# A change to a kernel

A Trainium2 kernel in raw Bass. Each change is traced through the code before it is run; then its result is given, and at the end why.

## The inputs

The reference program's inputs, by name, type and shape:

~~~text
x: float32 [8, 512, 256]
cond_256: float32 [8, 64]
L0_cond_q_right: float32 [4, 64]
L0_cond_spectral_gate: float32 [1, 1, 1, 64]
L0_ffn_W_in: float32 [256, 256]
L0_ffn_b_in: float32 [256]
L0_ffn_W_gate: float32 [256, 8]
L0_ffn_b_gate: float32 [8]
L0_ffn_W1: float32 [8, 256, 1024]
L0_ffn_b1: float32 [8, 1024]
L0_ffn_W2: float32 [8, 1024, 256]
L0_ffn_b2: float32 [8, 256]
L0_ffn_W_out: float32 [256, 256]
L0_ffn_b_out: float32 [256]
~~~

## The kernel

This version passes the check below. Parts that the changes do not touch are left out, as marked.

~~~python
import concourse.bass as bass
from concourse import mybir
from contextlib import ExitStack
def moe_program(nc, x, cond, q_right, gate, W_in, b_in, W_gate, b_gate, W1, b1, W2, b2, W_out, b_out, out):
    f32, f16, bf16, i32 = mybir.dt.float32, mybir.dt.float16, mybir.dt.bfloat16, mybir.dt.int32
    ALU, ACT, AX = mybir.AluOpType, mybir.ActivationFunctionType, mybir.AxisListType
    P = 128
    N, D = x.shape
    E, _, F = W1.shape
    KD, KF = D // P, F // P
    NT = N // P
    K = 2
    TS = 256
    H = TS // P
    NTILE = (K * N + E * (TS - 1)) // TS
    NA = NTILE * H
    CH = D // 4
    NCOND = cond.shape[0]
    XG = 4
    NG = NT // XG
    NP = NT // 2
    LG = 2
    LQ4 = 4
    LT = NT // LG
    zbuf = nc.dram_tensor("z_by_token", (N, 2 * D), f16, kind="Internal").ap()
    ybuf = nc.dram_tensor("y_by_choice", (K * N + NTILE * TS, D), f32, kind="Internal").ap()
    ctx = ExitStack()
    with ctx:
        def sb(name, shape, dt):
            return ctx.enter_context(nc.sbuf_tensor(name, shape, dt))
        def sem(name):
            return ctx.enter_context(nc.semaphore(name))
        bank = [ctx.enter_context(nc.psum_tensor(f"bank{i}", [P, 512], f32)) for i in range(8)]
        FB = [bank[i] for i in (0, 1, 6, 7)]
        XB = [bank[i] for i in (2, 3)]
        YB = [bank[i] for i in (4, 5)]
        LB = [bank[i] for i in (6, 7)]
        LASTB = [bank[i] for i in (4, 3)]
        NB4 = bank[4]
        TB = [bank[i] for i in (2, 3)]
        ZB = [bank[i] for i in (0, 1, 4, 5)]
        w1s = sb("w1s", [P, E, 2, KD, F], f16)
        w2s = sb("w2s", [P, E, 2, KF, D], f16)
        ident = sb("ident", [P, P], f32)
        ident16 = sb("ident16", [P, P], f16)
        ones = sb("ones", [P, P], f32)
        ones16 = sb("ones16", [P, P], f16)
        ones3 = sb("ones3", [3, P], bf16)
        before = sb("before", [P, P], f16)
        mask = sb("mask", [P, CH], f32)
        iota_row = sb("iota_row", [P, P], f32)
        iota_e = sb("iota_e", [P, E], f32)
        t16 = sb("t16", [P, NT], f16)
        iota16 = sb("iota16", [P, P, 2], f16)
        widx = sb("widx", [P, K, 2], f32)
        dhalf = sb("dhalf", [P, 2 * K, NA], f32)
        dsum = sb("dsum", [P, NA], f32)
        pad_row = sb("pad_row", [P, NA], f32)
        scan_keep = sb("scan_keep", [P, E, NT], f32)
        qsrc = sb("qsrc", [P, 4 + NCOND + 1], f32)
        wgr = sb("wgr", [P, KD, E], f32)
        brow = sb("brow", [E * KF + KD, P], f32)
        bgr = sb("bgr", [1, E], f32)
        b2b = sb("b2b", [P, E, D], f32)
        boutb = sb("boutb", [P, D], f32)
        wout = sb("wout", [P, KD, D], f32)
        sgn = sb("sgn", [P, 6, 4], f32)
        lq = sb("lq", [P, 2, 4], f32)
        rq = sb("rq", [P, 4, 4], f32)
        coef = sb("coef", [P, 2, 4], f32)
        ctmp = sb("ctmp", [P, 2, 4, 4], f32)
        nrm = sb("nrm", [P, 9, 2], f32)
        qsq = sb("qsq", [P, 16], f32)
        wg = sb("wg", [P, KD, P // LQ4], f32)
        bT = sb("bT", [P, E * KF + KD], f32)
        bg = sb("bg", [P, E], f32)
        front1 = w1s[:, 1:E].bitcast(f32).rearrange("p e l k f -> p (e l k f)")
        front2 = w2s[:, 1:E].bitcast(f32).rearrange("p e l k f -> p (e l k f)")
        def cut1(at, n, pattern, **sizes):
            return front1[:, at:at + n].rearrange(pattern, **sizes)
        def cut2(at, n, pattern, **sizes):
            return front2[:, at:at + n].rearrange(pattern, **sizes)
# ... lines 83 to 94 left out
        TE = NT * E
# ... lines 96 to 145 left out
        RAW = KD * F
# ... lines 147 to 152 left out
        RG = (3 * KF + 2 * KD) * TS
        gx = region[:, RG:RG + 2 * H * D].bitcast(f16).rearrange("p (s h d) -> p s h d", s=2, h=H)
        ysb = region[:, RG + 2 * H * D:RG + 4 * H * D].rearrange("p (s h d) -> p s h d", s=2, h=H)
        RR = RG + 4 * H * D
# ... lines 157 to 161 left out
        CT = 2
        NS = NT // CT
        SF = CT * K * D
        fin1 = w1s[:, 1:E].bitcast(f32).rearrange("p e l k f -> p (e l k f)")
        fin2 = w2s[:, 1:E].bitcast(f32).rearrange("p e l k f -> p (e l k f)")
        NF1 = (E - 1) * KD * F // SF
        def pairs(i):
            at = fin1[:, i * SF:(i + 1) * SF] if i < NF1 else fin2[:, (i - NF1) * SF:(i - NF1 + 1) * SF]
            return at.rearrange("p (t k d) -> p t k d", t=CT, k=K)
        ztok, y1r = (fin2[:, (NS - NF1 + i) * SF:(NS - NF1 + i + 1) * SF].rearrange(
            "p (s t d) -> p s t d", s=2, t=CT) for i in range(2))
        zt = fin2[:, (NS - NF1 + 2) * SF:(NS - NF1 + 3) * SF].rearrange("p (s t k c) -> p s t k c", s=2, t=CT, k=KD)
        XC = NT // 4
        xres = [region[:, RR:RR + XC * D], region[:, RR + XC * D:RR + 2 * XC * D],
                w1s[:, 0].bitcast(f32).rearrange("p l k f -> p (l k f)"),
                w2s[:, 0].bitcast(f32).rearrange("p l k f -> p (l k f)")]
        def residual(i):
            c, q = divmod(i, XC // CT)
            return xres[c][:, q * CT * D:(q + 1) * CT * D].rearrange("p (t d) -> p t d", t=CT)
        s_q, s_win, s_small, s_late = sem("q_loaded"), sem("win_loaded"), sem("small_loaded"), sem("late_loaded")
        s_gt = sem("gate_loaded")
# ... lines 183 to 201 left out
        s_wg = sem("gate_copied")
        s_xtp = sem("x_transposed")
        s_xt = sem("xt_copied")
        s_lgp, s_lgc, s_lgt = sem("logits_product"), sem("logits_copied"), sem("logits_transposed")
        s_zpr, s_zc, s_zsq = sem("z_product"), sem("z_copied"), sem("z_squared")
        s_zst = [sem(f"z_stored{i}") for i in range(4)]
        s_ml = sem("logits_less_max")
        s_exp = sem("exp_ready")
        s_m = sem("choices_ready")
        s_rank = sem("ranks_product")
        s_ord = sem("expert_order_ready")
        s_oh = sem("column_onehots_ready")
        s_ohu = sem("row_onehots_ready")
        s_ohp = sem("onehots_multiplied")
        s_te = sem("tile_ranks_ready")
        s_idx = sem("slot_map_ready")
        s_zn = sem("z_norm_ready")
        s_zt1, s_zt2 = sem("z_norm_transposed"), sem("z_norm_top_ready")
        s_zm = sem("z_norm_max_product")
        s_sq1, s_sq2 = sem("w1_squared"), sem("w2_squared")
        s_sp, s_s = sem("norms_summed"), sem("powers_ready")
        s_wh, s_wl = sem("weights_high"), sem("weights_low")
        s_bsq = sem("b1_squared")
        s_xmx, s_xm1 = sem("x_max_ready"), sem("x_max_transposed")
        s_xm2, s_xm3 = sem("x_top_ready"), sem("x_top_spread")
        s_wsq = sem("weff_squared")
        s_sx = sem("z_scale_ready")
        s_zlo = sem("z_split")
        s_ho = sem("exponents_ready")
        s_tab = sem("tables_ready")
        s_rte = sem("shares_ready")
        s_g = [sem(f"rows_gathered{i}") for i in range(2)]
        s_xd = [sem(f"rows_turned{i}") for i in range(2)]
        s_f = [sem(f"first_rows_gathered{i}") for i in range(H)]
        s_r0p = sem("first_rows_transposed")
        s_r0h, s_r0l = sem("first_rows_high"), sem("first_rows_low")
        s_mp = sem("mid_product")
        s_mf = sem("mid_relu")
        s_mh, s_mq = sem("mid_high"), sem("mid_split")
        s_yp, s_ys = sem("y_product"), sem("y_ready")
        s_sc = [sem(f"rows_scattered{i}") for i in range(2)]
        s_yi = [sem(f"pairs_loaded{i}") for i in range(NS)]
        s_y1 = sem("first_choice_scaled")
        s_z = sem("choices_mixed")
        s_zp = sem("mix_transposed")
        s_zt = sem("mix_copied")
        s_op = sem("out_product")
        s_xb = sem("x_plus_bias")
        s_o = sem("out_ready")
        s_xf = [sem(f"residual_loaded{i}") for i in range(4)]
        s_st = sem("out_stored")
        block = ctx.enter_context(nc.Block())
        x_t = x.rearrange("(t p) d -> p t d", p=P)
        out_t = out.rearrange("(t p) d -> p t d", p=P)
        z_t = zbuf.rearrange("(t p) d -> p t d", p=P)
        y_t = ybuf[0:K * N, :].rearrange("(t p k) d -> p t k d", p=P, k=K)
        def quarter(j, i):
            if i < 2:
                return raw1[:, i, :], w1s[:, j, 0, i, :], w1s[:, j, 1, i, :], s12[:, j, 0:1].bitcast(f32)
            k = slice((i - 2) * KF // 2, (i - 1) * KF // 2)
            return tuple(a.rearrange("p k d -> p (k d)") for a in (raw2[:, k], w2s[:, j, 0, k], w2s[:, j, 1, k])
                         ) + (s12[:, j, 1:2].bitcast(f32),)
        def later(i, n):
            return not isinstance(i, int) or i >= n
        GT = NT * P * K // TS // E
        def tiles(eng, step):
            for a in range(GT):
                step(a, a % 2, 0, a)
            with eng.Fori(1, E - 1) as g:
                for t in range(GT):
                    step(g * GT + t, t % 2, g, t)
            for a in range((E - 1) * GT, NTILE):
                step(a, a % 2, a // GT, a % GT)
        def combine(step):
            for i in range(NS):
                step(i, i % 2)
        XB0 = 30
        def load_channels(eng, half):
            rows = slice(half * CH, (half + 1) * CH)
            with nc.allow_non_contiguous_dma(reason="a few hundred words, one per channel"):
                eng.dma_start(qsrc[rows, 4:4 + NCOND], cond.rearrange("c q -> q c")).then_inc(s_q, 16)
                eng.dma_start(qsrc[rows, 0:4], q_right.rearrange("c q -> q c")).then_inc(s_q, 16)
        def load_gate(eng, half):
            rows = slice(half * CH, (half + 1) * CH)
            with nc.allow_non_contiguous_dma(reason="one word per channel"):
                eng.dma_start(qsrc[rows, 4 + NCOND:5 + NCOND], gate.rearrange("c q -> q c")).then_inc(s_gt, 16)
        @block.sync
        def _(sp):
            load_channels(sp, 0)
            sp.dma_start(winr[:], W_in.rearrange("(k p) n -> p k n", p=P)).then_inc(s_win, 16)
            for g in range(NG):
                sp.dma_start(xin[:, g * XG:(g + 1) * XG], x_t[:, g * XG:(g + 1) * XG, :]).then_inc(s_x[g], 16)
            sp.dma_start(wout[:], W_out.rearrange("(k p) n -> p k n", p=P)).then_inc(s_late, 16)
            sp.dma_start(boutb[:], b_out.partition_broadcast(P)).then_inc(s_late, 16)
            def load_w1(j):
                e = sp.value_load(order_i[0:1, j:j + 1], min_val=0, max_val=E - 1)
                if j:
                    sp.wait_ge(s_wl, 4 * j - 2)
                sp.dma_start(raw1[:], W1[bass.ds(e, 1)].rearrange("e (k p) f -> p (e k) f", p=P)).then_inc(s_w1, 16)
            def load_w2(j):
                e = sp.value_load(order_i[0:1, j:j + 1], min_val=0, max_val=E - 1)
                if j:
                    sp.wait_ge(s_wl, 4 * j)
                sp.dma_start(raw2[:], W2[bass.ds(e, 1)].rearrange("e (k p) f -> p (e k) f", p=P)).then_inc(s_w2, 16)
                sp.dma_start(b2b[:, j, :], b2[bass.ds(e, 1), :].rearrange("e d -> (e d)").partition_broadcast(P)
                             ).then_inc(s_w2, 16)
            def turn(a):
                sp.wait_ge(s_g[a % 2], 16 * H * ((a + 1) // 2))
                if a >= 2:
                    sp.wait_ge(s_mp, 4 * (a - 1))
                for h in range(H):
                    sp.dma_start(xsr[:, a % 2, :, h * P:(h + 1) * P], gx[:, a % 2, h, :], transpose=True
                                 ).then_inc(s_xd[a % 2], 16)
            def load_residual():
                sp.wait_ge(s_wl, 4 * E)
                sp.wait_ge(s_yp, N // TS + 1)
                for c in range(4):
                    sp.dma_start(xres[c].rearrange("p (t d) -> p t d", t=XC), x_t[:, c * XC:(c + 1) * XC, :]
                                 ).then_inc(s_xf[c], 16)
            def store_z(i):
                sp.wait_ge(s_zlo, i + 1)
                sp.dma_start(z_t[:, 2 * i:2 * i + 2, :], zst[:, i % 4].rearrange("p t l d -> p t (l d)")
                             ).then_inc(s_zst[i % 4], 16)
            for i in range(2):
                store_z(i)
            sp.wait_ge(s_ord, 1)
            load_w1(0)
            load_w2(0)
            for i in range(2, NP):
                store_z(i)
            sp.wait_ge(s_f[H - 1], 16)
            load_w1(1)
            turn(1)
            load_w2(1)
            for a in range(NTILE):
                if a + 2 < NTILE:
                    turn(a + 2)
                j = a // GT + 2
                if a % GT == 1 and j < E:
                    load_w1(j)
                if a % GT == 2 and j < E:
                    load_w2(j)
                if a == XB0 - 3:
                    load_residual()
            sp.wait_ge(s_sc[0], 16 * H * ((NTILE + 1) // 2))
            sp.wait_ge(s_sc[1], 16 * H * (NTILE // 2))
            for i in range(NS):
                sp.dma_start(pairs(i), y_t[:, i * CT:(i + 1) * CT]).then_inc(s_yi[i], 16)
            sp.wait_ge(s_st, 16 * NS)
        @block.gpsimd
        def _(pool):
            chain = [0]
            def link(ins):
                chain[0] += 1
                ins.then_inc(s_pc, 1)
                pool.wait_ge(s_pc, chain[0])
            g = nc.gpsimd
            link(g.memset(ident[:], 0.0))
            g.affine_select(out=ident[:], in_=ident[:], compare_op=ALU.not_equal, fill=1.0, base=0,
                            pattern=[[-1, P]], channel_multiplier=1).then_inc(s_id, 1)
            pool.wait_ge(s_id, 1)
            link(g.memset(mask[:], 0.0))
            link(g.affine_select(out=mask[:], in_=mask[:], compare_op=ALU.not_equal, fill=1.0, base=0,
                                 pattern=[[-1, CH]], channel_multiplier=1))
            g.affine_select(out=mask[:], in_=mask[:], compare_op=ALU.not_equal, fill=1.0, base=-CH,
                            pattern=[[-1, CH]], channel_multiplier=1).then_inc(s_mask, 1)
            link(g.memset(before[:], -1.0))
            link(g.affine_select(out=before[:], in_=before[:], compare_op=ALU.is_ge, fill=0.0, base=0,
                                 pattern=[[-1, P]], channel_multiplier=1))
            g.tensor_copy(ident16[:], ident[:])
            g.memset(ones[:], 1.0)
            g.memset(ones16[:], 1.0)
            g.memset(ones3[:], 1.0)
            g.memset(wg[:], 0.0)
            g.iota(iota_row[:], [[1, P]], base=0, channel_multiplier=0, allow_small_or_imprecise_dtypes=True)
            g.iota(iota_e[:], [[1, E]], base=-E, channel_multiplier=0, allow_small_or_imprecise_dtypes=True)
            g.iota(t16[:], [[0, 2], [P, NT // 2]], base=1, channel_multiplier=1, allow_small_or_imprecise_dtypes=True)
            g.iota(iota16[:], [[1, P], [0, 2]], base=0, channel_multiplier=0, allow_small_or_imprecise_dtypes=True)
            g.iota(widx[:], [[1, K], [K * N // 2, 2]], base=0, channel_multiplier=0,
                   allow_small_or_imprecise_dtypes=True)
            g.iota(pad_row[:], [[P, NA]], base=K * N + 2, channel_multiplier=1,
                   allow_small_or_imprecise_dtypes=True)
            link(g.memset(scan_keep[:], 1.0))
            g.memset(scan_keep[:, :, 0:1], 0.0).then_inc(s_const, 1)
            pool.wait_ge(s_b3f, 16)
            for q in range(3):
                link(g.tensor_copy(b3r[:, q, :], b3f[:, q, :]))
                if q < 2:
                    link(g.tensor_tensor(b3f[:, q + 1, :], b3f[:, q, :], b3r[:, q, :], ALU.subtract))
            link(g.tensor_scalar(bpc[:, 0, :], b3r[:, 0, :], ident[0:3, 0:1], None, ALU.mult))
            for q in range(1, 3):
# ... lines 393 to 403 left out
                link(g.tensor_scalar(low, u, hbr[:, 1, j:j + 1], 0.0, ALU.subtract, ALU.max))
                link(g.tensor_scalar(k2, low, hbr[:, 2, j:j + 1], -1.0, ALU.subtract, ALU.mult))
                link(g.tensor_scalar(k3, h12[:, j, 0:1], k2, hzf[:, 1:2], ALU.add, ALU.add))
                link(g.tensor_scalar(k4, h12[:, j, 1:2], k2, 127.0 - 77.0, ALU.subtract, ALU.add))
                link(g.tensor_scalar(k5, k2, 127.0, None, ALU.add))
                link(g.tensor_scalar(cbits[:, :, 0, j:j + 1], kk[:, 3:6, j:j + 1], 1.0, 254.0, ALU.max, ALU.min))
                link(g.tensor_scalar(cbits[:, :, 1, j:j + 1], cbits[:, :, 0, j:j + 1], float(1 << 23), None,
                                     ALU.mult))
                g.tensor_tensor(b1p[:, j, :], bT[:, 0:E * KF].rearrange("p (e c) -> p e c", e=E)[
                    :, bass.ds(e, 1), :].rearrange("p e c -> p (e c)"),
                    cbits[:, 2, 1, j:j + 1].bitcast(f32).to_broadcast([P, KF]), ALU.mult).then_inc(s_tab, 1)
            def gather(a):
                for h in range(H):
                    at = src[:, 1, a * H + h:a * H + h + 1]
                    g.indirect_dma_start(out=gx[:, a % 2, h, :], out_offset=None, in_=zbuf,
                                         in_offset=bass.IndirectOffsetOnAxis(ap=at, axis=0)
                                         ).then_inc(s_g[a % 2] if a else s_f[h], 16)
            def scatter(a):
                for h in range(H):
                    pool.wait_ge(s_ys, a + 1 + h * (a == NTILE - 1))
                    at = dst[:, a * H + h:a * H + h + 1]
                    g.indirect_dma_start(out=ybuf, out_offset=bass.IndirectOffsetOnAxis(ap=at, axis=0),
                                         in_=ysb[:, a % 2, h, :], in_offset=None).then_inc(s_sc[a % 2], 16)
            pool.wait_ge(s_idx, 1)
            for q in range(4):
                pool.wait_ge(s_zst[q], 16 * (NT // 8))
            gather(0)
            pool.wait_ge(s_ho, 1)
            table(0)
            gather(1)
            for a in range(NTILE):
                if a + 2 < NTILE:
                    if a == 0:
                        pool.wait_ge(s_r0p, 1)
                    else:
                        pool.wait_ge(s_xd[a % 2], 16 * H * ((a + 1) // 2))
                    gather(a + 2)
                if a % GT == 2 and a // GT + 1 < E:
                    table(a // GT + 1)
                if a:
                    scatter(a - 1)
            scatter(NTILE - 1)
            for i in range(NS):
                pool.wait_ge(s_o, i + 1)
                pool.dma_start(out_t[:, i * CT:(i + 1) * CT, :], residual(i)).then_inc(s_st, 16)
        @block.scalar
        def _(act):
            s = nc.scalar
            load_channels(act, 1)
            act.dma_start(brow[0:E * KF, :], b1.rearrange("e (c p) -> (e c) p", p=P)).then_inc(s_brow, 16)
            act.dma_start(brow[E * KF:E * KF + KD, :], b_in.rearrange("(k p) -> k p", p=P)).then_inc(s_brow, 16)
            for half in range(2):
                load_gate(act, half)
            act.dma_start(wgr[:], W_gate.rearrange("(k p) n -> p k n", p=P)).then_inc(s_small, 16)
            act.dma_start(bgr[:], b_gate.rearrange("(a e) -> a e", a=1)).then_inc(s_small, 16)
            act.dma_start(b3f[:, 0, :], b_in.partition_broadcast(3)).then_inc(s_b3f, 16)
            act.wait_ge(s_n2, 1)
            s.activation(nrm[:, 1, :], nrm[:, 0, :], ACT.Sqrt).then_inc(s_root, 1)
            s.activation(nrm[:, 8, :], nrm[:, 0, :], ACT.Exp, scale=0.0)
            def copy_xt(i):
                act.wait_ge(s_xtp, i + 1)
                s.activation(xt_sb[:, i].rearrange("p t k c -> p (t k c)"), TB[i % 2][:], ACT.Copy
                             ).then_inc(s_xt, 1)
            def exp(g):
                act.wait_ge(s_ml, g + 1)
                t = slice(g * LT, (g + 1) * LT)
                s.activation(ex[:, t], dl[:, t], ACT.Exp).then_inc(s_exp, 1)
            def z_out(i):
                act.wait_ge(s_zpr, i + 1)
                if i >= 4:
                    act.wait_ge(s_zst[i % 4], 16 * (i // 4))
                s.activation(zst[:, i % 4, :, 0, :], ZB[i % 4][:].rearrange("p (t d) -> p t d", t=2), ACT.Copy,
                             scale=sx[:, 0:1].bitcast(f32)).then_inc(s_zc, 1)
            def z_squares(i):
                act.wait_ge(s_zc, i + 1)
                if i:
                    act.wait_ge(s_zsq, i)
                s.activation(zj[:].rearrange("p (t d) -> p t d", t=2), zst[:, i % 4, :, 0, :], ACT.Square,
                             accum_out=zss[:, i:i + 1]).then_inc(s_zsq, 1)
            def w1_squares(j):
                act.wait_ge(s_w1, 16 * (j + 1))
                s.activation(w1s[:, j, 0].rearrange("p k f -> p (k f)"), raw1.rearrange("p k f -> p (k f)"),
                             ACT.Square, accum_out=wss[:, 0:1]).then_inc(s_sq1, 1)
            def w2_squares(j):
                act.wait_ge(s_w2, 32 * (j + 1))
                s.activation(w2s[:, j, 0].rearrange("p k f -> p (k f)"), raw2.rearrange("p k f -> p (k f)"),
                             ACT.Square, accum_out=wss[:, 1:2]).then_inc(s_sq2, 1)
            def piece(j, i):
                act.wait_ge(s_s, j + 1)
                raw, high, _, scale = quarter(j, i)
                s.activation(high, raw, ACT.Copy, scale=scale).then_inc(s_wh, 1)
            def copy_logits(g):
                act.wait_ge(s_lgp, g + 1)
                s.activation(lgt[:, g], LB[g][:], ACT.Copy).then_inc(s_lgc, 1)
# ... lines 498 to 517 left out
                if i == 6:
                    w1_squares(0)
                if i == 8:
                    w2_squares(0)
                if 12 < i < 15:
                    piece(0, i - 13)
            for i in range(2, 4):
                piece(0, i)
            act.wait_ge(s_te, 1)
            act.wait_ge(s_ho, 1)
            act.wait_ge(s_r0p, 1)
            s.activation(xsr[:, 0, 0:KD].rearrange("p m t -> p (m t)"), XB[0][:].bitcast(f16)[:, 0:KD * TS], ACT.Copy
                         ).then_inc(s_r0h, 1)
            def tile(a, par, j):
                r = act.value_load(tile_e[0:1, a:a + 1], min_val=0, max_val=E - 1)
                if a % GT == 0 and j < E:
                    act.wait_ge(s_tab, j + 1)
                for b in range(4):
                    act.wait_ge(s_mp, a * 4 + (b + 1))
                    if a:
                        act.wait_ge(s_mq, a * 4 + (b - 3))
                    for c in range(2):
                        f = 2 * b + c
                        m = s.activation(midf[:, b, c * TS:(c + 1) * TS], FB[b][:, c * TS:(c + 1) * TS], ACT.Relu,
                                         bias=b1p[:, bass.ds(r, 1), f:f + 1].rearrange("p e c -> p (e c)"),
                                         scale=cbits[:, 0, 1, bass.ds(r, 1)].bitcast(f32))
                    m.then_inc(s_mf, 1)
                if j + 1 < E:
                    if a % GT == 0:
                        w1_squares(j + 1)
                        w2_squares(j + 1)
                    if 0 < a % GT < 3:
                        for i in range(2):
                            piece(j + 1, 2 * (a % GT - 1) + i)
            for a in range(NTILE):
                tile(a, a % 2, a // GT)
            def copy_mix(i, par):
                act.wait_ge(s_zp, i + 1)
                if i >= 2:
                    act.wait_ge(s_op, i - 1)
                s.activation(zt[:, par].rearrange("p t k c -> p (t k c)"), bank[par][:], ACT.Copy).then_inc(s_zt, 1)
            def scale_first(i, par):
                act.wait_ge(s_yi[i], 16)
                act.wait_ge(s_rte, 1)
                if i >= 2:
                    act.wait_ge(s_z, (i - 1) * CT)
                for t in range(CT):
                    s.activation(y1r[:, par, t, :], pairs(i)[:, t, 0, :], ACT.Copy,
                                 scale=route[:, 0, i * CT + t:i * CT + t + 1]).then_inc(s_y1, 1)
                if i >= 1:
                    copy_mix(i - 1, 1 - par)
            combine(scale_first)
            copy_mix(NS - 1, (NS - 1) % 2)
        @block.vector
        def _(dve):
            v = nc.vector
            chain = [0]
            def link(ins):
                chain[0] += 1
                ins.then_inc(s_dc, 1)
                dve.wait_ge(s_dc, chain[0])
            def bc(ap, shape):
                return ap.to_broadcast(shape)
            link(v.memset(sgn[:], 1.0))
            flat = sgn[:].rearrange("p r m -> p (r m)")
            for at, n in ((1, 3), (7, 1), (9, 1), (14, 1)):
                v.memset(flat[:, at:at + n], -1.0)
            for rows, at, n in ((slice(0, CH), 17, 3), (slice(0, CH), 23, 1), (slice(CH, P), 18, 1),
                                (slice(CH, P), 21, 1)):
                last = v.memset(flat[rows, at:at + n], -1.0)
            link(last)
            dve.wait_ge(s_q, 16 * 4)
            def row(first, rows, r):
                t = qsrc[rows, first:first + 4].rearrange("p (c d) -> p c d", d=2)
                return t[:, ::(-1 if r & 2 else 1), ::(-1 if r & 1 else 1)]
            for half in range(2):
                rows = slice(half * CH, (half + 1) * CH)
                for k in range(2):
                    v.tensor_copy(lq[rows, k, :].rearrange("p (c d) -> p c d", d=2), row(4, rows, 2 * k + half))
            for j in range(4):
                last = v.tensor_copy(rq[:, j, :].rearrange("p (c d) -> p c d", d=2), row(0, slice(0, P), j))
            last.then_inc(s_lr, 1)
            dve.wait_ge(s_lr, 1)
            v.tensor_tensor(rq[:], rq[:], sgn[:, 0:4, :], ALU.mult)
            link(v.tensor_tensor(lq[:], lq[:], sgn[:, 4:6, :], ALU.mult))
            link(v.tensor_tensor(ctmp[:], bc(lq[:].unsqueeze(2), [P, 2, 4, 4]), bc(rq[:].unsqueeze(1), [P, 2, 4, 4]),
                                 ALU.mult))
            link(v.tensor_reduce(coef[:], ctmp[:], AX.X, ALU.add))
            dve.wait_ge(s_mask, 1)
            v.tensor_tensor(rt.rearrange("p k (i c) -> p (k i) c", i=4), bc(mask[:].unsqueeze(1), [P, 8, CH]),
# ... lines 608 to 613 left out
            def x_max(g):
                dve.wait_ge(s_x[g], 16)
                v.tensor_reduce(xmax[:, g:g + 1], xin[:, g * XG:(g + 1) * XG].rearrange("p t d -> p (t d)"), AX.X,
                                ALU.max, apply_absolute_value=True).then_inc(s_xmx, 1)
# ... lines 618 to 646 left out
            def powers(j, at):
                dve.wait_ge(s_sp, j + 1)
                link(v.tensor_copy(wn[:, j], at))
                link(v.tensor_scalar(hw[:, j], wn[:, j].bitcast(i32), 24, None, ALU.logical_shift_right))
                link(v.tensor_scalar(hk[:, j], hw[:, j], -1.0, 204.0, ALU.mult, ALU.add))
                v.tensor_scalar(s12[:, j], hk[:, j], 23, None, ALU.logical_shift_left).then_inc(s_s, 1)
                dve.wait_ge(s_s, j + 1)
            def piece(j, i):
                raw, high, low, scale = quarter(j, i)
                dve.wait_ge(s_wh, 4 * j + i + 1)
                v.scalar_tensor_tensor(low, raw, scale, high, ALU.mult, ALU.subtract).then_inc(s_wl, 1)
            def x_top():
                dve.wait_ge(s_xm1, 1)
                v.tensor_reduce(xtop[:], bank[5][0:1, 0:P], AX.X, ALU.max).then_inc(s_xm2, 1)
            def z_scale():
                dve.wait_ge(s_xm3, 1)
                v.tensor_copy(sqo[:, 1:1 + E], bank[5][:, 256:256 + E])
                link(v.tensor_scalar(zbd[:, 0:1], bank[5][:, 192:193], 2.0 * D, None, ALU.mult))
                link(v.tensor_tensor(zbd[:, 1:2], zbd[:, 0:1], bank[5][:, 257 + E:258 + E], ALU.mult))
                link(v.scalar_tensor_tensor(zbd[:, 2:3], bank[5][:, 256 + E:257 + E], 2.0, zbd[:, 1:2], ALU.mult,
                                            ALU.add))
                link(v.tensor_scalar(hz[:], zbd[:, 2:3].bitcast(i32), 24, None, ALU.logical_shift_right))
                link(v.tensor_scalar(sx[:, 1:2], hz[:], -1.0, 204.0, ALU.mult, ALU.add))
                v.tensor_scalar(sx[:, 0:1], sx[:, 1:2], 23, None, ALU.logical_shift_left).then_inc(s_sx, 1)
                dve.wait_ge(s_sx, 1)
            def exponents():
                v.tensor_scalar(ho[:, 1:1 + E], sqo[:, 1:1 + E].bitcast(i32), 24, None, ALU.logical_shift_right)
                link(v.tensor_copy(hzf[:, 0:1], hz[:]))
                v.tensor_copy(hf[:, 1:1 + E], ho[:, 1:1 + E])
                v.tensor_scalar(hzf[:, 1:2], hzf[:, 0:1], 127.0 - 154.0, None, ALU.add)
                link(v.tensor_scalar(hzf[:, 2:3], hzf[:, 0:1], -77.0, None, ALU.add))
            def z_low(i):
                dve.wait_ge(s_zc, i + 1)
                for t in range(2):
                    last = v.scalar_tensor_tensor(zst[:, i % 4, t, 1, :], ZB[i % 4][:, t * D:(t + 1) * D],
                                                  sx[:, 0:1].bitcast(f32), zst[:, i % 4, t, 0, :], ALU.mult,
                                                  ALU.subtract)
                last.then_inc(s_zlo, 1)
# ... lines 685 to 689 left out
                def wide(i):
                    return bc(mx[:, i, t].unsqueeze(2), T3)
# ... lines 692 to 755 left out
            NB = NT // 2
# ... lines 757 to 807 left out
            def shares():
                link(v.tensor_scalar(mx[:, 3, :], mx[:, 2, :], 1.0, None, ALU.add))
                link(v.reciprocal(route[:, 0, :], mx[:, 3, :]))
                v.tensor_tensor(route[:, 1, :], route[:, 0, :], mx[:, 2, :], ALU.mult).then_inc(s_rte, 1)
            def y_out(a, par):
                r = dve.value_load(tile_e[0:1, a:a + 1], min_val=0, max_val=E - 1)
                dve.wait_ge(s_yp, a + 1)
                if a >= 2:
                    dve.wait_ge(s_sc[par], a // 2 * (16 * H))
                for h in range(H):
                    last = v.scalar_tensor_tensor(ysb[:, par, h, :], YB[par][:, h * D:(h + 1) * D],
                                                  cbits[:, 1, 1, bass.ds(r, 1)].bitcast(f32),
                                                  b2b[:, bass.ds(r, 1), :].rearrange("p e d -> p (e d)"),
                                                  ALU.mult, ALU.add)
                last.then_inc(s_ys, 1)
# ... lines 823 to 838 left out
            def add_bias(i):
                c, q = divmod(i, NS // 4)
                if q == 0:
                    dve.wait_ge(s_xf[c], 16)
                v.tensor_tensor(residual(i), residual(i), bc(boutb[:].unsqueeze(1), [P, CT, D]), ALU.add
                                ).then_inc(s_xb, 1)
            dve.wait_ge(s_te, 1)
            dve.wait_ge(s_r0p, 1)
            v.tensor_copy(xsr[:, 0, KD:2 * KD].rearrange("p m t -> p (m t)"), XB[1][:].bitcast(f16)[:, 0:KD * TS]
                          ).then_inc(s_r0l, 1)
            dve.wait_ge(s_tab, 1)
            dve.wait_ge(s_late, 16 * 2)
            for a in range(NTILE):
                tile(a, a % 2, a // GT)
                for i in range(2 * (a - XB0), 2 * (a - XB0) + 2):
                    if 0 <= i < NS:
                        add_bias(i)
            r = dve.value_load(tile_e[0:1, NTILE - 1:NTILE], min_val=0, max_val=E - 1)
            dve.wait_ge(s_sc[0], NTILE // 2 * (16 * H))
            for h in range(H):
                dve.wait_ge(s_yp, NTILE + h)
                v.scalar_tensor_tensor(ysb[:, 0, h, :], LASTB[h][:, 0:D],
                                       cbits[:, 1, 1, bass.ds(r, 1)].bitcast(f32),
                                       b2b[:, bass.ds(r, 1), :].rearrange("p e d -> p (e d)"), ALU.mult, ALU.add
                                       ).then_inc(s_ys, 1)
            def finish(i, par):
                dve.wait_ge(s_op, i + 1)
                dve.wait_ge(s_xb, i + 1)
                v.tensor_tensor(residual(i), bank[2 + par][:].rearrange("p (t d) -> p t d", t=CT), residual(i),
                                ALU.add).then_inc(s_o, 1)
            def mix(i, par):
                if i >= 2:
                    dve.wait_ge(s_zp, i - 1)
                for t in range(CT):
                    dve.wait_ge(s_y1, i * CT + t + 1)
                    v.scalar_tensor_tensor(ztok[:, par, t, :], pairs(i)[:, t, 1, :],
                                                  route[:, 1, i * CT + t:i * CT + t + 1], y1r[:, par, t, :],
                                                  ALU.mult, ALU.add).then_inc(s_z, 1)
                if i >= 2:
                    finish(i - 2, par)
            combine(mix)
            finish(NS - 2, 0)
            finish(NS - 1, 1)
        @block.tensor
        def _(pe):
            mm, tr = nc.tensor.matmul, nc.tensor.transpose
            NR = E * KF + KD
            pe.wait_ge(s_id, 1)
            for i in range(12):
                mm(bank[5][:, 0:P], ident[:], ident[:], start=True, stop=True)
            pe.wait_ge(s_brow, 16 * 2)
            tr(bank[7][:, 0:NR], brow[:], ident[0:NR, 0:NR]).then_inc(s_btp, 1)
            def x_pair(i):
                g = 2 * i // XG
                pe.wait_ge(s_x[g], 16)
                if i >= 2:
                    pe.wait_ge(s_xt, i - 1)
                for t in range(2):
                    for k in range(KD):
                        last = tr(TB[i % 2][:, (t * KD + k) * P:(t * KD + k + 1) * P],
                                  xin[:, 2 * i + t, k * P:(k + 1) * P], ident[:])
                last.then_inc(s_xtp, 1)
            def logits_half(g):
                pe.wait_ge(s_xt, (g + 1) * NP // 2)
                for k in range(KD):
                    for q in range(LQ4):
                        t = g * LT + q * (LT // LQ4)
                        last = mm(LB[g][q * (P // LQ4):(q + 1) * (P // LQ4), :], wg[:, k, :],
                                  xt_t[:, t:t + LT // LQ4, k, :], start=(k == 0), stop=(k == KD - 1))
                last.then_inc(s_lgp, 1)
            def logits_t(g):
                pe.wait_ge(s_lgc, g + 1)
                for b in range(LT // LQ4):
                    last = tr(LB[g][:, b * P:(b + 1) * P], lgt[:, g, b * P:(b + 1) * P], ident[:])
                last.then_inc(s_lgt, 1)
            def z_pair(i):
                if i >= 4:
                    pe.wait_ge(s_zlo, i - 3)
                if i == 3:
                    pe.wait_ge(s_sx, 1)
                mm(ZB[i % 4][:], ones3[:], bin3[:], start=True, stop=False, skip_group_check=True)
                for t in range(2):
                    for k in range(KD):
                        last = mm(ZB[i % 4][:, t * D:(t + 1) * D], xt_sb[:, i, t, k, :], weff[:, k, :],
                                  start=False, stop=(k == KD - 1), skip_group_check=True)
                last.then_inc(s_zpr, 1)
            def rows_of_slots(k):
                pe.wait_ge(s_ohu, k + 1)
                pe.wait_ge(s_oh, k + 1)
                for t in range(NT):
                    half, i = divmod(t, NT // 2)
                    m = 2 * k + half
                    last = mm(bank[7][:, m * NA:(m + 1) * NA], ohb[:, k, t // 2, :, t % 2],
                              oha[:, k, t // 2, :, t % 2], start=(i == 0), stop=(i == NT // 2 - 1))
                last.then_inc(s_ohp, 1)
# ... lines 934 to 937 left out
            for ki in range(KD):
                for kj in range(KD):
                    mm(bank[1][:, ki * D:(ki + 1) * D], rt[:, kj, ki * P:(ki + 1) * P], winr[:, kj, :],
                       start=(kj == 0), stop=(kj == KD - 1))
            for kd in range(KD):
                for kj in range(KD):
                    last = mm(bank[6][:, kd * D:(kd + 1) * D], winr[:, kj, kd * P:(kd + 1) * P], rt[:, kj, :],
                              start=(kj == 0), stop=(kj == KD - 1))
            last.then_inc(s_wep, 1)
# ... lines 947 to 951 left out
            for ki in range(KD):
                for kd in range(KD):
                    mm(bank[7][:, 128 + ki * E:128 + (ki + 1) * E], wefft[:, kd, ki * P:(ki + 1) * P], wgr[:, kd, :],
                       start=(kd == 0), stop=(kd == KD - 1))
            pe.wait_ge(s_rep, 1)
            for kd in range(KD):
                mm(bank[7][:, 192:192 + E], binrep[:, kd, :], wgr[:, kd, :], start=(kd == 0), stop=False)
            mm(bank[7][:, 192:192 + E], ones[0:1, :], bgr[:], start=False, stop=True).then_inc(s_wgp, 1)
            for i in range(5, 8):
                x_pair(i)
            def norms(j, at):
                pe.wait_ge(s_sq1, j + 1)
                pe.wait_ge(s_sq2, j + 1)
                mm(at, ones[:], wss[:], start=True, stop=True).then_inc(s_sp, 1)
            pe.wait_ge(s_wg, 1)
            pe.wait_ge(s_b3, 1)
# ... lines 968 to 980 left out
            pe.wait_ge(s_wsq, 1)
            mm(bank[5][:, 256:256 + E + 2], ones[:], bss[:], start=True, stop=True)
            mm(bank[5][:, 192:193], ones[0:1, :], xtop[:], start=True, stop=True).then_inc(s_xm3, 1)
            for i in range(2, NP):
                z_pair(i)
                if i == 2:
                    pe.wait_ge(s_m, LG)
                    m_et = m16[:].rearrange("p e t -> p (e t)")
                    mm(TB[0][:, 0:E * NT], before[:], m_et, start=True, stop=True)
                    mm(TB[0][:, E * NT:2 * E * NT], ones16[:], m_et, start=True, stop=True).then_inc(s_rank, 1)
                if i == 11:
                    rows_of_slots(0)
# ... lines 993 to 998 left out
            pe.wait_ge(s_zt2, 1)
            mm(NB4[:, 0:1], ones[0:1, :], ztop[:], start=True, stop=True).then_inc(s_zm, 1)
            def w1_at(e, l, k, c):
                return w1s[:, bass.ds(e, 1), l, k, c * P:(c + 1) * P].rearrange("p e f -> p (e f)")
            def w2_at(e, l, c):
                return w2s[:, bass.ds(e, 1), l, c, :].rearrange("p e f -> p (e f)")
            def first_layer(a, par, e, count, rank=None):
# ... lines 1006 to 1010 left out
                for b in range(4):
                    if later(a, 1):
                        pe.wait_ge(s_mf, a * 4 + (b - 3))
                    for c in range(2):
                        o = FB[b][:, c * TS:(c + 1) * TS]
                        for k in range(KD):
                            w = w1_at(e, 0, k, 2 * b + c)
                            mm(o, w, xs[:, par, 0, k, :], start=(k == 0), stop=False)
                            mm(o, w, xs[:, par, 1, k, :], start=False, stop=False)
                            last = mm(o, w1_at(e, 1, k, 2 * b + c), xs[:, par, 0, k, :], start=False,
                                      stop=(k == KD - 1))
                    last.then_inc(s_mp, 1)
                    if b == 1 and rank is not None:
                        norms(rank, XB[0][:, 0:2])
            def last_rows(e):
                pe.wait_ge(s_ys, NTILE - 2)
                pe.wait_ge(s_mq, NTILE * 4)
                for h in range(H):
                    for f in range(KF):
                        b, c = divmod(f, 2)
                        for l, w in ((0, 0), (1, 0), (0, 1)):
                            last = mm(LASTB[h][:, 0:D],
                                      mids[:, 0, l, b, c * TS + h * P:c * TS + (h + 1) * P], w2_at(e, w, f),
                                      start=(f == 0 and l == 0 and w == 0), stop=(f == KF - 1 and w == 1))
                    last.then_inc(s_yp, 1)
            def second_layer(a, par, e):
                if later(a, 2):
                    pe.wait_ge(s_ys, a - 1)
                for b in range(4):
                    pe.wait_ge(s_mq, a * 4 + (b + 1))
                    for c in range(2):
                        f = 2 * b + c
                        for l, w in ((0, 0), (1, 0), (0, 1)):
                            for h in range(H):
                                last = mm(YB[par][:, h * D:(h + 1) * D],
                                          mids[:, par, l, b, c * TS + h * P:c * TS + (h + 1) * P], w2_at(e, w, f),
                                          start=(f == 0 and l == 0 and w == 0 and h == 0),
                                          stop=(f == KF - 1 and w == 1), skip_group_check=True)
                last.then_inc(s_yp, 1)
            def expert(a):
                return pe.value_load(tile_e[0:1, bass.ds(a, 1)], min_val=0, max_val=E - 1)
            def tile(a, par, g, t):
                e = expert(a)
                if t == 0 and (not isinstance(a, int) or g < E):
                    pe.wait_ge(s_wl, g * 4 + 4)
                split = not isinstance(a, int) or g + 1 < E
                first_layer(a, par, e, g * (GT // 2) + (t + 1) // 2, g + 1 if t == 1 and split else None)
                if later(a, 1):
                    last = expert(a - 1)
                    if t == 2 and split:
                        pe.wait_ge(s_s, g + 2)
                    second_layer(a - 1, 1 - par, last)
            for h in range(H):
                pe.wait_ge(s_f[h], 16)
                for m in range(2 * KD):
                    at = m % KD * TS + h * P
                    last = tr(XB[m // KD][:].bitcast(f16)[:, at:at + P], gx[:, 0, h, m * P:(m + 1) * P], ident16[:])
            last.then_inc(s_r0p, 1)
            pe.wait_ge(s_te, 1)
            tiles(pe, tile)
            last_rows(expert(NTILE - 1))
            def project(i, par):
                pe.wait_ge(s_zt, i + 1)
                if i >= 2:
                    pe.wait_ge(s_o, i - 1)
                for t in range(CT):
                    for k in range(KD):
                        last = mm(bank[2 + par][:, t * D:(t + 1) * D], zt[:, par, t, k, :], wout[:, k, :],
                                  start=(k == 0), stop=(k == KD - 1))
                last.then_inc(s_op, 1)
            def mix_t(i, par):
                if i >= 2:
                    pe.wait_ge(s_zt, i - 1)
                for t in range(CT):
                    pe.wait_ge(s_z, i * CT + t + 1)
                    for k in range(KD):
                        last = tr(bank[par][:, (t * KD + k) * P:(t * KD + k + 1) * P],
                                  ztok[:, par, t, k * P:(k + 1) * P], ident[:])
                last.then_inc(s_zp, 1)
                if i >= 1:
                    project(i - 1, 1 - par)
            combine(mix_t)
            project(NS - 1, (NS - 1) % 2)
_ARGS = ['x', 'cond_256', 'L0_cond_q_right', 'L0_cond_spectral_gate', 'L0_ffn_W_in', 'L0_ffn_b_in', 'L0_ffn_W_gate',
         'L0_ffn_b_gate', 'L0_ffn_W1', 'L0_ffn_b1', 'L0_ffn_W2', 'L0_ffn_b2', 'L0_ffn_W_out', 'L0_ffn_b_out']
def kernel(**inputs):
    import numpy as _np
    import concourse.bacc as _bacc
    from concourse import mybir as _mybir
    from concourse.bass_utils import run_bass_kernel_spmd as _run
    nc = _bacc.Bacc("TRN2", target_bir_lowering=False, num_devices=1)
    arrays, args = {}, []
    for name in _ARGS:
        a = _np.ascontiguousarray(inputs[name])
        if name == 'x':
            a = a.reshape(-1, a.shape[-1])
        if name == 'L0_cond_spectral_gate':
            a = a.reshape(1, -1)
        arrays[f"in_{name}"] = a
        args.append(nc.dram_tensor(f"in_{name}", a.shape, _mybir.dt.from_np(a.dtype), kind="ExternalInput").ap())
    shape = _np.shape(inputs['x'])
    out = nc.dram_tensor("out_0", (shape[0] * shape[1], shape[2]), _mybir.dt.float32, kind="ExternalOutput").ap()
    moe_program(nc, *args, out)
    r = _run(nc, [arrays], core_ids=[0])
    return r.results[0]["out_0"].reshape(shape)
~~~

## The check

Each version is built for the chip and then run in the instruction-level simulator with its race detector on. The run must end, and the outputs must be finite and agree with the reference within bounds. A version can fail by a data race, a semaphore race, a deadlock, NaN or inf, wrong values, a read of memory that it has not written, or a refusal by the build. The simulator fills memory that was never written with NaN and refuses most reads of bytes that still belong to an earlier tile.

## Change 1, to the kernel above

~~~diff
--- before.py
+++ after.py
@@ -36,6 +36,7 @@
         YB = [bank[i] for i in (4, 5)]
         LB = [bank[i] for i in (6, 7)]
         LASTB = [bank[i] for i in (4, 3)]
+        ENDB = [bank[i] for i in (3, 4)]
         NB4 = bank[4]
         TB = [bank[i] for i in (2, 3)]
         ZB = [bank[i] for i in (0, 1, 4, 5)]
@@ -241,6 +242,7 @@
         s_yp, s_ys = sem("y_product"), sem("y_ready")
         s_sc = [sem(f"rows_scattered{i}") for i in range(2)]
         s_yi = [sem(f"pairs_loaded{i}") for i in range(NS)]
+        s_y0 = [sem(f"first_pairs_loaded{t}") for t in range(CT)]
         s_y1 = sem("first_choice_scaled")
         s_z = sem("choices_mixed")
         s_zp = sem("mix_transposed")
@@ -249,7 +251,7 @@
         s_xb = sem("x_plus_bias")
         s_o = sem("out_ready")
         s_xf = [sem(f"residual_loaded{i}") for i in range(4)]
-        s_st = sem("out_stored")
+        s_st, s_st2 = sem("out_stored"), sem("last_out_stored")
         block = ctx.enter_context(nc.Block())
         x_t = x.rearrange("(t p) d -> p t d", p=P)
         out_t = out.rearrange("(t p) d -> p t d", p=P)
@@ -345,9 +347,18 @@
                     load_residual()
             sp.wait_ge(s_sc[0], 16 * H * ((NTILE + 1) // 2))
             sp.wait_ge(s_sc[1], 16 * H * (NTILE // 2))
-            for i in range(NS):
+            for t in range(CT):
+                sp.dma_start(pairs(0)[:, t:t + 1], y_t[:, t:t + 1]).then_inc(s_y0[t], 16)
+            for i in range(1, NS):
                 sp.dma_start(pairs(i), y_t[:, i * CT:(i + 1) * CT]).then_inc(s_yi[i], 16)
-            sp.wait_ge(s_st, 16 * NS)
+            sp.wait_ge(s_o, NS - 1)
+            sp.dma_start(out_t[:, (NS - 2) * CT:(NS - 1) * CT, :], residual(NS - 2)).then_inc(s_st2, 16)
+            for t in range(CT):
+                sp.wait_ge(s_o, NS + t)
+                sp.dma_start(out_t[:, (NS - 1) * CT + t:(NS - 1) * CT + t + 1, :], residual(NS - 1)[:, t:t + 1]
+                             ).then_inc(s_st2, 16)
+            sp.wait_ge(s_st2, 16 * 3)
+            sp.wait_ge(s_st, 16 * (NS - 2))
         @block.gpsimd
         def _(pool):
             chain = [0]
@@ -443,7 +454,7 @@
                 if a:
                     scatter(a - 1)
             scatter(NTILE - 1)
-            for i in range(NS):
+            for i in range(NS - 2):
                 pool.wait_ge(s_o, i + 1)
                 pool.dma_start(out_t[:, i * CT:(i + 1) * CT, :], residual(i)).then_inc(s_st, 16)
         @block.scalar
@@ -557,11 +568,14 @@
                     act.wait_ge(s_op, i - 1)
                 s.activation(zt[:, par].rearrange("p t k c -> p (t k c)"), bank[par][:], ACT.Copy).then_inc(s_zt, 1)
             def scale_first(i, par):
-                act.wait_ge(s_yi[i], 16)
+                if i:
+                    act.wait_ge(s_yi[i], 16)
                 act.wait_ge(s_rte, 1)
                 if i >= 2:
                     act.wait_ge(s_z, (i - 1) * CT)
                 for t in range(CT):
+                    if i == 0:
+                        act.wait_ge(s_y0[t], 16)
                     s.activation(y1r[:, par, t, :], pairs(i)[:, t, 0, :], ACT.Copy,
                                  scale=route[:, 0, i * CT + t:i * CT + t + 1]).then_inc(s_y1, 1)
                 if i >= 1:
@@ -878,7 +892,11 @@
                     finish(i - 2, par)
             combine(mix)
             finish(NS - 2, 0)
-            finish(NS - 1, 1)
+            dve.wait_ge(s_xb, NS)
+            for t in range(CT):
+                dve.wait_ge(s_op, NS + t)
+                v.tensor_tensor(residual(NS - 1)[:, t], ENDB[t][:, 0:D], residual(NS - 1)[:, t], ALU.add
+                                ).then_inc(s_o, 1)
         @block.tensor
         def _(pe):
             mm, tr = nc.tensor.matmul, nc.tensor.transpose
@@ -1090,7 +1108,13 @@
                 if i >= 1:
                     project(i - 1, 1 - par)
             combine(mix_t)
-            project(NS - 1, (NS - 1) % 2)
+            pe.wait_ge(s_zt, NS)
+            pe.wait_ge(s_o, NS - 2)
+            for t in range(CT):
+                for k in range(KD):
+                    last = mm(ENDB[t][:, 0:D], zt[:, (NS - 1) % 2, t, k, :], wout[:, k, :], start=(k == 0),
+                              stop=(k == KD - 1))
+                last.then_inc(s_op, 1)
 _ARGS = ['x', 'cond_256', 'L0_cond_q_right', 'L0_cond_spectral_gate', 'L0_ffn_W_in', 'L0_ffn_b_in', 'L0_ffn_W_gate',
          'L0_ffn_b_gate', 'L0_ffn_W1', 'L0_ffn_b1', 'L0_ffn_W2', 'L0_ffn_b2', 'L0_ffn_W_out', 'L0_ffn_b_out']
 def kernel(**inputs):
~~~

### Trace

1. The diff, hunk by hunk.
   - `ENDB` names banks 3 and 4.
   - `s_y0` adds CT = 2 semaphores.
   - `s_st2` adds one semaphore.
   - SP: `pairs(0)` is loaded by two DMAs, one per t, each on `s_y0[t]`, and the loop starts at 1. SP then stores `residual(NS - 2)` and the two halves of `residual(NS - 1)` on `s_st2`. The closing waits are 48 on `s_st2` and `16 * (NS - 2)` on `s_st`.
   - Pool stores only the first NS - 2 chunks.
   - ACT: `scale_first(0)` waits on `s_y0[t]` inside its t loop.
   - DVE: `finish(NS - 1, 1)` becomes two adds, each reading one ENDB bank and raising `s_o`.
   - PE: `project(NS - 1, ...)` becomes two products, one per ENDB bank, each raising `s_op`.

2. Sizes. The code gives `CT = 2` and `NS = NT // CT`. `XB0 = 30` with two `add_bias` calls per tile, and `x_pair` and `z_pair` up to index 11 and beyond, fit NT = 32, so NS = 16. This value is a reading of the constants; the waits below are symbolic in NS, apart from NS being even. `finish(NS - 2, 0)` in both versions already requires that evenness. Two D-wide halves fill a 512-word bank, so D = 256 and `ENDB[t][:, 0:D]` takes half a bank.

3. The first load. `pairs(0)[:, t:t + 1]` is [P, 1, K, D], and so is `y_t[:, t:t + 1]`. Together t = 0 and t = 1 cover all that the old chunk 0 covered. Both are issued after the `s_sc[0]` and `s_sc[1]` waits, which stay in place, so the scatters and the users of the weight area precede them just as they precede chunk 1.

4. Does anyone read chunk 0 too early? ACT at i = 0 runs `act.wait_ge(s_y0[t], 16)` before reading `pairs(0)[:, t, 0, :]`. The Trainium skill's DMA page says only the full 16 means that all data landed, and warns about two DMAs in flight sharing a semaphore; here each t has its own. DVE reads `pairs(0)[:, t, 1, :]` after `s_y1 >= t + 1`, which ACT raises from an activation following the wait on `s_y0[t]`. At t = 0 DVE touches only the t = 0 half, covered by `s_y0[0]`. At t = 1 ACT has passed `s_y0[1]`. For i >= 1 the wait on `s_yi[i]` is kept and the DMA still raises it. `s_yi[0]` has neither increment nor wait left; nothing hangs on it.

5. `s_op` counts. In `mix_t(i)` PE calls `project(i - 1)` for i = 1..15, so projects 0..14 bring `s_op` to 15 = NS - 1. The new products raise it to 16 and then 17. DVE waits `NS + t`: 16 for t = 0, 17 for t = 1. Each increment sits on the last matmul of its t (k = KD - 1). ACT's `copy_mix` waits at most `s_op >= 14`, so it is unaffected. Counts agree.

6. `s_o` counts. `mix(i)` calls `finish(i - 2)`, so finishes 0..13 give 14; `finish(NS - 2, 0)` gives 15; the two adds give 16 and 17. SP waits 15 before storing chunk 14, 16 before chunk 15's t = 0 and 17 before its t = 1. Pool waits i + 1 for i = 0..13. Every threshold matches the add that wrote the stored bytes, and DVE alone increments.

7. Bank 3 reuse. Chunk 13 was projected into `bank[2 + 1]` and read by `finish(13, 1)`, which raises `s_o` to 14. PE waits `pe.wait_ge(s_o, NS - 2)` = 14 before any ENDB write. Bank 3 is therefore drained before t = 0 writes it.

8. Bank 4 reuse is the new access: can an older reader still be in it? Its former users are YB[0] and LASTB[0]; `LASTB = (4, 3)`. DVE reads `LASTB[h]` in the loop before `combine(mix)`, each read raising `s_ys`. Those reads sit ahead of `finish(13)` on DVE. The skill's PSUM page states that the VectorE queue is strict FIFO, and its VectorE page says the next op starts only after the pipe empties, with an exception for ops that are not held. More firmly, a scatter in Pool waits on `s_ys` before sending those rows, SP waits for the full `s_sc` counts, the pair loads follow, and ACT, DVE and PE act only on those. So the bank 4 read is complete by a semaphore chain well before PE writes. The partial `tile` text of DVE is left out, but its YB reads are the printed `y_out`, which precede their scatters likewise.

9. Concurrent access at the end. While PE writes bank 3 (t = 0), DVE may still read bank 2 in `finish(14, 0)`. While PE writes bank 4 (t = 1), DVE may read bank 3. ACT's last copy reads bank 1, and `s_zt >= NS` has passed by then. No two engines share a bank. That is the purpose of the split: in the old single bank, an early read of t = 0 would have met PE's t = 1 write.

10. Accumulation. Each ENDB half is one group with start at k = 0 and stop at k = KD - 1, alone in its bank, so clearing bits by its first matmul harms no open group. The matmul operands match `project`: `zt[:, 1, t, k, :]` and `wout[:, k, :]`. `zt` slot 1 holds chunk 15 after `s_zt` reaches 16, and no later copy overwrites it.

11. DVE operands. `residual(NS - 1)[:, t]` is [P, D], as is `ENDB[t][:, 0:D]`; one PSUM input and one SBUF input, output in SBUF, in place on identical bytes. `dve.wait_ge(s_xb, NS)` replaces the `s_xb` wait of `finish(15)`, whose threshold was also 16. `add_bias` reaches index 15 within the tiles, as `finish(15)` already required.

12. Stores. SP reads residual t = 0 while DVE writes t = 1: separate D-word ranges. Destination slices in `out_t` for chunk 14, tile 30 and tile 31 are disjoint from Pool's 0..13. The three stores share `s_st2`, but only the total of 48 is awaited, so early completions from a later store mislead nobody. Pool's 14 stores give 224 = 16 * 14 on `s_st`.

13. Can it hang? All pair loads are issued by SP before its first `s_o` wait, so the combine phase does not depend on SP afterwards. PE's wait for `s_o` 14 needs `finish(13)`, which needs `s_op` 14 from `project(13)`, called in `mix_t(14)`. DVE's `finish(14)` needs `s_op` 15 from `project(14)`, ahead of the tail. `s_zt` 16 needs `copy_mix(15)`, whose needs are `s_zp` 16 and `s_op` 14. No cycle. Three more semaphores are small against the 256 on the core, of which some are reserved.

14. Weighing. No fault was found. The riskiest new access is PE's write into bank 4 through ENDB[1], closed by `pe.wait_ge(s_o, NS - 2)` behind the scatter chain of the LASTB reads. The counts of `s_op`, `s_o`, `s_st` and `s_st2` all meet. The forecast is a pass.

Verdict before the run: it passes the check (chance of passing: 93 in 100).

### Result

The version passed the check.

## Why change 1 passed

A near version failed with a semaphore race:

~~~text
SemaphoreRace: SP (I-554) increments semaphore 223:out_stored from 224 to 240 and is not ordered after Pool (I-15687)'s wait for it >= 224, which can be met by Pool (I-1488) (incremented it to 16), Pool (I-1490) (incremented it to 32), Pool (I-1492) (incremented it to 48), Pool (I-1494) (incremented it to 64), Pool (I-1496) (incremented it to 80), Pool (I-1498) (incremented it to 96), Pool (I-1500) (incremented it to 112), Pool (I-1502) (incremented it to 128), Pool (I-1504) (incremented it to 144), Pool (I-1506) (incremented it to 160), Pool (I-1508) (incremented it to 176), Pool (I-1510) (incremented it to 192), Pool (I-1512) (incremented it to 208), Pool (I-1514) (incremented it to 224) a [cut]
~~~

From that version to this one:

~~~diff
--- before.py
+++ after.py
@@ -252,5 +252,5 @@
         s_o = sem("out_ready")
         s_xf = [sem(f"residual_loaded{i}") for i in range(4)]
-        s_st = sem("out_stored")
+        s_st, s_st2 = sem("out_stored"), sem("last_out_stored")
         block = ctx.enter_context(nc.Block())
         x_t = x.rearrange("(t p) d -> p t d", p=P)
@@ -353,10 +353,11 @@
                 sp.dma_start(pairs(i), y_t[:, i * CT:(i + 1) * CT]).then_inc(s_yi[i], 16)
             sp.wait_ge(s_o, NS - 1)
-            sp.dma_start(out_t[:, (NS - 2) * CT:(NS - 1) * CT, :], residual(NS - 2)).then_inc(s_st, 16)
+            sp.dma_start(out_t[:, (NS - 2) * CT:(NS - 1) * CT, :], residual(NS - 2)).then_inc(s_st2, 16)
             for t in range(CT):
                 sp.wait_ge(s_o, NS + t)
                 sp.dma_start(out_t[:, (NS - 1) * CT + t:(NS - 1) * CT + t + 1, :], residual(NS - 1)[:, t:t + 1]
-                             ).then_inc(s_st, 16)
-            sp.wait_ge(s_st, 16 * (NS + 1))
+                             ).then_inc(s_st2, 16)
+            sp.wait_ge(s_st2, 16 * 3)
+            sp.wait_ge(s_st, 16 * (NS - 2))
         @block.gpsimd
         def _(pool):
~~~

The place most easily broken is the completion counting of the final stores, which are now split between Pool and SP. Here `s_st` is raised by Pool alone: NS - 2 = 14 stores of 16 make 224, which SP's `sp.wait_ge(s_st, 16 * (NS - 2))` awaits. SP's own three stores raise `s_st2` to 48, and `sp.wait_ge(s_st2, 16 * 3)` awaits the total.

In the near version SP's three stores also raised `s_st`, up to 272. The message names an SP increment from 224 to 240 that is not ordered after a Pool wait for 224. That Pool wait is not in the printed lines; it is likely one that completes Pool's own stores. The rule comes from the message: another engine's increment that a wait on that semaphore does not count must be ordered after that wait or after the increments that it counts. The DMA page of the Trainium skill supports it: increments of DMAs in flight on one semaphore can fill a wait meant for another. The line `s_st, s_st2 = sem("out_stored"), sem("last_out_stored")` and the two `s_st2` increments remove the mixing.

The second risk is ENDB in banks 3 and 4. `pe.wait_ge(s_o, NS - 2)` comes after `finish(13, 1)` for bank 3, and the `s_ys`, scatter and pair-load chain precedes it for bank 4.

On a chip. No chip run of this version is shown, and a pass in the simulator leaves that open.

The trace in hindsight. The forecast was right. Step 12 decided the stores: 16 * 14 = 224 on `s_st`, 48 on `s_st2`. It closed sharing among SP's three stores by the awaited total, but did not say that a semaphore raised by both engines would have been the danger.

Step 8 is false in "Its former users are YB[0] and LASTB[0]": bank 4 is also `NB4` and `ZB[2]`, both used earlier, so its conclusion stands. The message's 224 confirms the guess NS = 16 of step 2, since 14 * 16 = 224. The pass settles the doubts of steps 7 to 9 over banks 3 and 4 in the simulator. Step 8's remark on the unprinted DVE `tile` rested on left-out lines.

To carry over. When stores of one output are split between Pool and SP, check that each engine's DMAs raise a semaphore of their own, with each awaited total equal to that engine's count times 16.
